# A change to a kernel

A Trainium2 kernel in Tile. Each change is traced through the code before it is run; then its result is given, and at the end why.

## The inputs

The reference program's inputs, by name, type and shape:

~~~text
x: float32 [4, 1024, 1024]
ctx_1024: float32 [4, 1024, 512]
L0_xattn_Wq: float32 [128, 512]
L0_xattn_bq: float32 [128]
L0_xattn_Wk: float32 [128, 512]
L0_xattn_bk: float32 [128]
L0_ffn_gate_w: float32 [8, 1024]
L0_ffn_w1: float32 [8, 704, 1024]
L0_ffn_w2: float32 [8, 1024, 704]
L0_ffn_w3: float32 [8, 704, 1024]
L0_ffn_sw1: float32 [704, 1024]
L0_ffn_sw2: float32 [1024, 704]
L0_ffn_sw3: float32 [704, 1024]
L0_ffn_expert_bias: float32 [8]
~~~

## The kernel

This version passes the check below. Parts that the changes do not touch are left out, as marked.

~~~python
import itertools
from contextlib import ExitStack
import concourse.bass as bass
import concourse.bass_types as bass_types
import concourse.tile as tile
from concourse import mybir
from concourse._compat import with_exitstack
F32 = mybir.dt.float32
BF16 = mybir.dt.bfloat16
I32 = mybir.dt.int32
AF = mybir.ActivationFunctionType
ALU = mybir.AluOpType
AX = mybir.AxisListType
PSUM = bass.MemoryType.PSUM
DRAM = bass.MemoryType.DRAM
P = 128
B, S, D = 4, 1024, 1024
C = 512
T = B * S
NT = T // P
HID = 704
E = 8
KC = D // P
CC = C // P
CH = CC // 2
NF = HID // P
TAIL = HID - NF * P
FC = NF + 1
W13 = 2 * HID
G = 2
SLOT = 512
NQ = SLOT // P
NS = 2 * T // SLOT + E - 1
NJ = T // SLOT
EPS = 1e-5
LEAST = 32
ROW = D + 32
EARLY = 5
_WIDTHS = dict(ident=P, tri=P, ones=P, before=E * E, upto=E * E, region=E, expert=E, full=NJ,
               slot=NS, part=1, token=NT, half=1)
_AT, CONSTS = {}, 0
for _k, _w in _WIDTHS.items():
    _AT[_k] = (CONSTS, CONSTS + _w)
    CONSTS += _w
def _bc(ap, axis, shape):
    return ap.unsqueeze(axis).to_broadcast(shape)
@with_exitstack
def xattn_moe_kernel(ctx: ExitStack, tc: tile.TileContext, x, ctxT, wqT, wkT, bqk, gwT, ebias,
                     w13, w2, w2t, sw13, sw2, sw2t, consts, out):
    nc = tc.nc
    dram = ctx.enter_context(tc.tile_pool(name="dram", bufs=1, space=DRAM))
    w13b = dram.tile([E * P, KC * W13], BF16, name="w13b")
    w2b = dram.tile([E * P, NF * D], BF16, name="w2b")
    w2tb = dram.tile([E * TAIL, D], BF16, name="w2tb")
    xrows = nc.dram_tensor("xrows", (E * T, ROW // 2), I32, kind="Internal").ap()
    x2d = [dram.tile([2 * P, D], F32, name=f"x2d_{i}") for i in range(NT // 2)]
    xtd = dram.tile([NT // 2, P, KC, 2 * P], F32, name="xtd")
    cp = ctx.enter_context(tc.tile_pool(name="cp", bufs=1))
    con = cp.tile([P, CONSTS], F32, name="con")
    def const(k):
        return con[:, _AT[k][0] : _AT[k][1]]
    ident = const("ident")
    trib, onesb = (cp.tile([P, P], BF16, name=f"{k}b") for k in ("tri", "ones"))
    before = const("before").rearrange("p (i j) -> p i j", j=E)
    count = cp.tile([P, NT + 1, E], F32, name="count")
    nc.vector.memset(count[:, 0, :], 0.0)
    li = cp.tile([P, NS, NQ], I32, name="li")
    wi = cp.tile([P, NS], I32, name="wi")
    wti = cp.tile([P, NS], I32, name="wti")
    width = cp.tile([P, NS, 1 + NQ], I32, name="width")
    beyond = cp.tile([P, NS, NQ], I32, name="beyond")
    tokens_of = [cp.tile([P, NQ], I32, name=f"toks_{i}") for i in range(NS)]
    listed = [dram.tile([P, D], BF16, name=f"listed_{i}") for i in range(NS * NQ)]
    xturned = [dram.tile([P, KC, SLOT], BF16, name=f"xturned_{i}") for i in range(NS)]
    places = bass_types.dram_disjoint_views(xrows, 2 * NT)
    transposes = ctx.enter_context(ExitStack())
    ps_t = transposes.enter_context(tc.tile_pool(name="ps_t", bufs=2, space=PSUM))
# ... lines 78 to 80 left out
    def pool(stack, name, bufs=1, side="left"):
        return stack.enter_context(
            tc.tile_pool(name=name, bufs=bufs, side=side, reuse_waits="tile"))
    def whole(ap):
        return ap
    def matmuls(pp, w, xT, blocks=KC, part=whole, start=True):
        for c in range(blocks):
            nc.tensor.matmul(part(pp), w(c), part(xT(c)), start=start and c == 0,
                             stop=c == blocks - 1, skip_group_check=not start)
        return pp
    def upwards(w, xT, hT, bank, hp, tail, n, part=whole, sp=None):
        def of(f):
            return matmuls(next(bank), lambda c: w[:, c, f * P : (f + 1) * P], xT, part=part)
# ... lines 94 to 97 left out
        for f in range(NF):
            pa, pb = of(f), of(NF + f)
            sg = (sp or hp).tile([P, SLOT], F32, tag="sg", name=f"sg_{n}_{f}", bufs=2)
# ... lines 101 to 104 left out
    def block(s):
        cur["xb"] = xb = cps[1].tile([P, 2, KC, 2 * P], F32, tag="xb", name=f"xb_{s}")
        nc.sync.dma_start(xb.rearrange("p u c k -> p u (c k)"),
                          xtd[2 * s : 2 * (s + 1)].rearrange("u p c k -> p u (c k)"))
    def of_two(ap):
        return ap.rearrange("p (u v t) -> p u v t", u=2, v=2)
    def two_tails(pt, hT, hp, n):
        pv, hv = of_two(pt), of_two(hT[:, NF, :])
        st = hp.tile([P, 2, P], F32, tag="st", name=f"st_{n}")
        sv = hp.tile([TAIL, 2, P], F32, tag="sv", name=f"sv_{n}")
        nc.scalar.activation(st[:TAIL], pv[:TAIL, :, 0, :], AF.Silu)
        nc.scalar.activation(st[TAIL:], pv[:TAIL, :, 1, :], AF.Silu)
        nc.scalar.copy(sv, pv[TAIL:, :, 0, :])
        nc.vector.tensor_tensor(hv[:TAIL, :, 0, :], st[:TAIL], sv, ALU.mult)
        nc.vector.tensor_tensor(hv[TAIL:, :, 1, :], st[TAIL:], pv[TAIL:, :, 1, :], ALU.mult)
    def differences(eng, one, a11, a12, a21, a22, low, rows):
        tt = eng.tensor_tensor
        if rows:
            tt(one[0], a21, a22, ALU.add)
            tt(one[1], one[0], a11, ALU.subtract)
            tt(one[2], a12, one[1], ALU.subtract)
            tt(low, a11, a21, ALU.subtract)
        else:
            tt(one[0], a12, a11, ALU.subtract)
            tt(one[1], a22, one[0], ALU.subtract)
            tt(one[2], a21, one[1], ALU.subtract)
            tt(low, a22, a12, ALU.subtract)
    def shared_up(s):
        xb = cur["xb"]
        cur["hT"] = hT = cps[1].tile([P, FC, SLOT], F32, tag="hT", name=f"hTc_{s}")
        return xb, hT
    def first_up(sp):
        xb, hT = shared_up(0)
        return upwards(sw13_sb, lambda c: xb[:, :, c, :], hT,
                       (bank(f"pu_{i}") for i in itertools.count()), cps[1], two_tails, "c0", sp=sp)
    def seven(a, b, pa, pb, pc_, blocks, between):
        a11, a12, a22, s1, s2, s4, s3 = a
        b11, b21, b22, t1, t2, t4, t3 = b
# ... lines 143 to 146 left out
        matmuls(pa, s2, t2, blocks, start=False)
# ... lines 148 to 150 left out
        matmuls(pa, s3, t3, blocks, start=False)
        between(4)
        matmuls(pc_, s4, b22, blocks, start=False)
        between(5)
        matmuls(pa, a22, t4, blocks, start=False)
# ... lines 156 to 159 left out
    HALF, KH, M = KC // 2, NF // 2, NF * P
    SQ = P // 4
    LT = S // P
    with ExitStack() as a:
# ... lines 164 to 172 left out
        def psum(name, bufs):
            return ps_a.enter_context(tc.tile_pool(name=name, bufs=bufs, space=PSUM))
        def pieces(experts):
            for e in experts:
                rows = slice(e * P, (e + 1) * P)
                for c in range(KC):
                    cols = slice(c * W13, (c + 1) * W13)
                    h, c = divmod(c, HALF)
                    src = w13[e * P + c * SQ : e * P + (c + 1) * SQ]
                    nc.gpsimd.dma_start(
                        w13b[rows, cols].rearrange("(j f) n -> j f n", j=4),
                        src.rearrange("f (j h n) -> j h f n", j=4, h=2)[:, h], max_dma_last_dim=8192)
                    yield
                for f in range(NF):
                    cols = slice(f * D, (f + 1) * D)
                    nc.gpsimd.dma_start(w2b[rows, cols], w2[rows, cols], max_dma_last_dim=8192)
                    yield
                tails = slice(e * TAIL, (e + 1) * TAIL)
                nc.gpsimd.dma_start(w2tb[tails, :], w2t[tails, :], max_dma_last_dim=8192)
                yield
        def convert(e):
            for _ in pieces((e,)):
                pass
        converting = pieces(range(EARLY))
        def transposed(dsts, src, n, second=None):
            for h, dst in enumerate(dsts):
                pt = ps_t.tile([P, HALF, P], F32, tag="pt", name=f"pt_{n}_{h}")
                for j in range(HALF):
                    c = h * HALF + j
                    nc.tensor.transpose(pt[:, j, :], src[:, c * P : (c + 1) * P], ident)
                if h and second:
                    nc.vector.tensor_copy(dst, pt)
                else:
                    nc.scalar.copy(dst, pt)
        def statistics(src, n):
            st = sm.tile([P, 2, 6], F32, tag="st", name=f"st_{n}")
            for h in range(2):
                nc.vector.bn_stats(st[:, h, :], src[:, h * 512 : (h + 1) * 512])
            mv = sm.tile([P, 2], F32, tag="mv", name=f"mv_{n}")
            nc.vector.bn_aggr(mv, st.rearrange("p h s -> p (h s)"))
            rn = sm.tile([P, 2], F32, tag="rn", name=f"rn_{n}", bufs=12)
            nc.gpsimd.tensor_scalar(rn[:, :1], mv[:, 1:], EPS, None, ALU.add)
            nc.gpsimd.tensor_tensor(rn[:, :1], rn[:, :1], const("half"), ALU.pow)
            nc.gpsimd.tensor_scalar(rn[:, 1:], mv[:, :1], rn[:, :1], -1.0, ALU.mult, ALU.mult)
            return rn
        qs, ks, aTs, ats, es = {}, {}, {}, {}, {}
        def queries(b):
            qs[b] = p1.tile([P, S], F32, tag="qT", name=f"qT_{b}")
            ks[b] = p1.tile([P, S], F32, tag="kT", name=f"kT_{b}")
            return half_queries(b)
        def to_turn(b):
            aTs[b] = (p3 if b % 2 else p1).tile([P, KC, S], F32, tag="aT", name=f"aT_{b}", bufs=1)
        contexts = {}
        def load_context(b, k, i):
            contexts[k, i] = p1.tile([P, CH, 256], F32, tag=f"ct{i}", name=f"ct_{b}_{k}_{i}", bufs=2)
            nc.sync.dma_start(contexts[k, i],
                              ctxT[b, :, i * CH : (i + 1) * CH, k * 256 : (k + 1) * 256])
        def ask_contexts(b, ks):
            for k, i in itertools.product(ks, range(2)):
                load_context(b, k, i)
        def half_queries(b):
            for h in range(2):
                pq = ps_e.tile([P, 2, 2, 256], F32, tag="pe", name=f"pq_{b}_{h}")
# ... lines 236 to 255 left out
        def energies(b, m):
            es[m] = pe = ps_e.tile([P, 2, 512], F32, tag="pe", name=f"pe_{b}_{m}")
            for h in range(2):
                nc.tensor.matmul(pe[:, h, :], qs[b][:, m * P : (m + 1) * P],
                                 ks[b][:, h * 512 : (h + 1) * 512], start=True, stop=True)
            nm = sm.tile([P, 1], F32, tag="nm", name=f"nm_{b}_{m}")
            nc.vector.tensor_reduce(nm, pe, AX.XY, ALU.max, negate=True)
            return nm
        def softmax(b, m, nm):
            at = p1.tile([P, S], F32, tag="at", name=f"at_{b}_{m}", bufs=2)
            su = sm.tile([P, 1], F32, tag="su", name=f"su_{b}_{m}")
            nc.scalar.activation(at, es.pop(m).rearrange("p h n -> p (h n)"), AF.Exp, bias=nm,
                                 accum_out=su)
            ats[b, m] = at, su
        def scaled(b, m, on_scalar):
            at, su = ats[b, m]
            rc = sm.tile([P, 1], F32, tag="rc", name=f"rc_{b}_{m}")
            nc.vector.reciprocal(rc, su)
            if on_scalar:
                nc.scalar.mul(at, at, rc)
            else:
                nc.vector.tensor_scalar_mul(at, at, rc)
        def turned(b, m, second=None):
            aT = aTs[b][:, :, m * P : (m + 1) * P]
            transposed([aT[:, :HALF], aT[:, HALF:]], ats.pop((b, m))[0], f"a{b}_{m}", second)
        def quarters(b):
            aT = aTs[b]
            return [aT[:, k * HALF : (k + 1) * HALF, h * 512 : (h + 1) * 512]
                    for k, h in ((0, 0), (0, 1), (1, 0), (1, 1))]
        t_sums = {}
        def first_sums(b, part):
            if b not in t_sums:
                t_sums[b] = [p4.tile([P, HALF, 512], F32, tag=f"t{i}", name=f"t{i}_{b}")
                             for i in range(2)]
            cols = slice(part * 256, (part + 1) * 256)
            b11, b12, _, b22 = (q[:, :, cols] for q in quarters(b))
            one, two = (t[:, :, cols] for t in t_sums[b])
            nc.vector.tensor_tensor(one, b12, b11, ALU.subtract)
            nc.vector.tensor_tensor(two, b22, one, ALU.subtract)
        def third_sum(b):
            _, two, four = t_sums[b]
            nc.vector.tensor_tensor(four, quarters(b)[2], two, ALU.subtract)
        def fourth_sum(b):
            b12, b22 = quarters(b)[1::2]
            nc.vector.tensor_tensor(b12, b22, b12, ALU.subtract)
        xin, xqs, xTs, x1s, norms = {}, {}, {}, {}, {}
        def load(g):
            x1 = p2.tile([P, D], F32, tag="x1", name=f"x1_{g}", bufs=7)
            nc.sync.dma_start(x1, x[g * P : (g + 1) * P, :])
            xin[g] = x1
        def load_quarters(g):
            xqs[g] = xq = p4.tile([P, 4, D // 4], F32, tag="xq", name=f"xq_{g}", bufs=2)
            quarters_of(xq, x[g * P : (g + 1) * P, :])
        def quarters_of(dst, src):
            src = src.rearrange("(i a) (j f) -> j a i f", a=SQ, j=4)
            for j in range(4):
                nc.sync.dma_start(dst[j * SQ : (j + 1) * SQ], src[j])
        def tokens(g):
            xTs[g] = [p3.tile([P, HALF, P], F32, tag=f"x{g % 2}{h}", name=f"xT_{g}_{h}",
                              bufs=1 + g % 2 * h)
                      for h in range(2)]
            src = xqs.pop(g).rearrange("p i (h c f) -> p h i c f", h=2, f=SQ)
            for h, dst in enumerate(xTs[g]):
                nc.vector.transpose(dst.rearrange("p c (i a) -> p i c a", a=SQ), src[:, h])
        def first_norm(g):
            x1 = xin.pop(g)
            rn = norms.pop(g)
            nc.scalar.activation(x1, x1, AF.Identity, bias=rn[:, 1:])
            x1s[g] = x1, rn[:, :1]
        def row_sums(g):
            (a11, a12), (a21, a22) = xTs[g], xTs[g + 1]
            one = [p3.tile([P, HALF, P], F32, tag=f"s{i}", name=f"s{i}_{g}", bufs=1)
                   for i in range(3)]
            differences(nc.gpsimd, one, a11, a12, a21, a22, a21, True)
            return a11, a12, a22, *one, a21
        def product(g, b, a, between):
            b11, b12, b21, b22 = quarters(b)
            one, two, four = t_sums[b]
            pa, pb, pc_ = (ps_m.tile([P, 512], F32, tag=k, name=f"{k}_{g}") for k in ("pa", "pb", "pc"))
            adds = ((0, 0, pa), (1, 1, pc_), (0, 1, pa), (0, 0, pb), (1, 1, pa), (0, 1, pc_),
                    (1, 0, pa))
            def then(k):
                v, h, py = adds[k]
                x1, rs = x1s[g + v]
                cols = slice(h * 512, (h + 1) * 512)
                nc.vector.scalar_tensor_tensor(x1[:, cols], py, rs, x1[:, cols], ALU.mult, ALU.add)
                if k == 5:
                    stored(g)
                if k == 6:
                    stored(g + 1)
                between(k)
            seven([lambda c, w=w: w[:, c, :] for w in a],
                  [lambda c, w=w: w[:, c, :] for w in (b11, b21, b22, one, two, four, b12)],
                  pa, pb, pc_, HALF, then)
        def stored(g):
            x1 = x1s[g][0]
            nc.sync.dma_start(x2d[g // 2][g % 2 * P : (g % 2 + 1) * P, :], x1)
            norms[g] = statistics(x1, f"2_{g}")
        ys, ms, xtTs, spreads = {}, {}, {}, {}
        def back(g):
            ys[g] = y = p2.tile([P, 4, D // 4], F32, tag="y", name=f"y_{g}")
            quarters_of(y, x2d[g // 2][g % 2 * P : (g % 2 + 1) * P, :])
        def masked(g):
            ms[g] = m = sm.tile([P, 2, 2, 4], F32, tag="m", name=f"m_{g}", bufs=2)
            for v in range(2):
                nc.vector.tensor_tensor(m[:, v], _bc(quarter, 1, [P, 2, 4]),
                                        _bc(norms[g + v], 2, [P, 2, 4]), ALU.mult)
        def spread(g):
            pt = ps_t.tile([P, 16], F32, tag="pt", name=f"sp_{g}")
            nc.tensor.matmul(pt, fold, ms.pop(g).rearrange("p v r i -> p (v r i)"), start=True,
                             stop=True)
            spreads[g] = sp = sm.tile([P, 2, 2, 4], F32, tag="sp", name=f"sp_{g}", bufs=2)
            nc.vector.tensor_copy(sp.rearrange("p v r i -> p (v r i)"), pt)
        def normed(g):
            v = g % 2
            sp, y = spreads[g - v], ys[g]
            for i in range(4):
                nc.scalar.activation(y[:, i], y[:, i], AF.Identity, bias=sp[:, v, 1, i : i + 1],
                                     scale=sp[:, v, 0, i : i + 1])
        def turn(g):
            v = g % 2
            if v == 0:
                xtTs[g] = p2.tile([P, KC, 2 * P], F32, tag="xtT", name=f"xtT_{g}", bufs=1)
            xtT = xtTs[g - v]
            nc.vector.transpose(
                xtT[:, :, v * P : (v + 1) * P].rearrange("p c (i a) -> p i c a", a=SQ),
                ys.pop(g).rearrange("p i (c f) -> p i c f", f=SQ))
            if v:
                nc.sync.dma_start(xtd[g // 2], xtT)
        def gate_parts(g):
            xtT = xtTs.pop(g)
            gp = ps_t.tile([P, 2 * P], F32, tag="pt", name=f"gp_{g}")
            for r in range(2):
                for j in range(4):
                    nc.tensor.matmul(gp[32 * j : 32 * (j + 1), :], gw_sb[:, 2 * j + r, :],
                                     xtT[:, 2 * j + r, :], start=r == 0, stop=r == 1)
            gs = p2.tile([P, 2 * P], F32, tag="gs", name=f"gs_{g}", bufs=1)
            nc.scalar.copy(gs, gp)
            return gs
        def gate(lg, gs):
            for i in range(G):
                nc.tensor.matmul(lg[:, i, :], gs[:, i * P : (i + 1) * P], sel, start=True, stop=True)
        def exponents(g, lg):
            ex = sm.tile([P, G, E], F32, tag="ex", name=f"ex_{g}")
            nc.scalar.activation(ex, lg, AF.Exp, scale=-1.0)
            return ex
        def route(g, ex):
            full, one = [P, G, E, E], [P, E, E]
            nc.vector.tensor_scalar_add(ex, ex, 1.0)
            sc = sm.tile([P, G, E], F32, tag="sc", name=f"sc_{g}")
            nc.vector.reciprocal(sc, ex)
            sb = sm.tile([P, G, E], F32, tag="sb", name=f"sb_{g}")
            nc.vector.tensor_tensor(sb, sc, _bc(eb_sb, 1, [P, G, E]), ALU.add)
            gt = sm.tile(full, F32, tag="gt", name=f"gt_{g}", bufs=2)
            eq = sm.tile(full, F32, tag="eq", name=f"eq_{g}", bufs=2)
# ... lines 411 to 416 left out
            place = sm.tile([P, G, E], F32, tag="place", name=f"place_{g}")
            nc.vector.tensor_reduce(place, gt, AX.X, ALU.add)
            mask = sm.tile([P, G, E], BF16, tag="mask", name=f"mask_{g}")
            nc.vector.tensor_single_scalar(mask, place, 2.0, ALU.is_lt)
            ss = sm.tile([P, 2, G], F32, tag="ss", name=f"ss_{g}")
            ohs = []
            for k in range(2):
                oh = sm.tile([P, G, E], F32, tag="oh", name=f"oh_{g}_{k}", bufs=4)
                nc.vector.tensor_single_scalar(oh, place, float(k), ALU.is_equal)
                ps = sm.tile([P, G, E], F32, tag="prs", name=f"prs_{g}_{k}")
# ... lines 427 to 430 left out
        def counts(pc_, mask):
            for i, w in enumerate((trib, onesb)):
                nc.tensor.matmul(pc_[:, i].rearrange("p g e -> p (g e)"), w,
                                 mask.rearrange("p g e -> p (g e)"), start=True, stop=True)
        def lists_of(g, pc_, ohs):
# ... lines 436 to 439 left out
            rank = sm.tile([P, G, E], F32, tag="rank", name=f"rank_{g}")
            nc.vector.tensor_tensor(rank, count[:, tiles, :], pc_[:, 0], ALU.add)
            at = sm.tile([P, G, E], F32, tag="rat", name=f"rat_{g}")
            nc.vector.tensor_tensor(at, rank, _bc(const("region"), 1, [P, G, E]), ALU.add)
            tois = []
            for k in range(2):
                pr = sm.tile([P, G, E], F32, tag="pr", name=f"pr_{g}_{k}")
                nc.vector.tensor_tensor(pr, ohs[k], at, ALU.mult)
                to = sm.tile([P, G], F32, tag="to", name=f"to_{g}_{k}")
                nc.vector.tensor_reduce(to, pr, AX.X, ALU.add)
                toi = sm.tile([P, G], I32, tag="toi", name=f"toi_{g}_{k}", bufs=4)
# ... lines 451 to 453 left out
        def weights_of(g, ss):
            made = []
            for i in range(G):
                w = sm.tile([P, 2, 2], F32, tag="w", name=f"w_{g}_{i}", bufs=4)
                nc.vector.tensor_tensor(w, _bc(norms.pop(g + i), 2, [P, 2, 2]),
                                        _bc(ss[:, :, i], 1, [P, 2, 2]), ALU.mult)
                rr = p2.tile([P, 2, ROW], BF16, tag="rr", name=f"rr_{g}_{i}")
                nc.gpsimd.tensor_copy(
                    rr[:, :, D:].bitcast(I32),
                    _bc(const("token")[:, g + i : g + i + 1], 1, [P, 2, (ROW - D) // 2]))
                made.append((w, rr))
            return made
        def weighted(g, w, rr):
            x2 = x1s.pop(g)[0]
            for k in range(2):
                nc.scalar.activation(rr[:, k, :D], x2, AF.Identity, bias=w[:, 1, k : k + 1],
                                     scale=w[:, 0, k : k + 1])
        def scatter(g, tois, rrs):
            for i in range(G):
                for k in range(2):
                    nc.gpsimd.indirect_dma_start(
                        out=places[2 * (g + i) + k],
                        out_offset=bass.IndirectOffsetOnAxis(ap=tois[k][:, i : i + 1], axis=0),
                        in_=rrs[i][1][:, k, :].bitcast(I32), in_offset=None)
        def features(dst, src, blocks):
            n = len(blocks)
            for j in range(4):
                h, c = divmod(blocks[0], HALF)
                nc.sync.dma_start(
                    dst(slice(j * SQ, (j + 1) * SQ), slice(blocks[0], blocks[0] + n)),
                    src[c * SQ : (c + n) * SQ, 2 * j + h, :].rearrange("(c f) n -> f c n", f=SQ))
        wq_sb, wk_sb = ([wp.tile([P, CH, P], F32, name=f"{n}{i}_sb") for i in range(2)]
# ... lines 486 to 491 left out
        bqk_sb = wp.tile([P, 2], F32, name="bqk_sb")
# ... lines 493 to 498 left out
        with tc.manual_schedule(engines=vector_scalar | {mybir.EngineType.SP}):
            ps_e = psum("ps_e", 3)
            for dst, k in ((trib, "tri"), (onesb, "ones")):
                nc.vector.tensor_copy(dst, const(k))
            halves = queries(0)
            next(halves)
# ... lines 505 to 508 left out
            gw_sb = wp.tile([P, KC, 32], F32, name="gw_sb")
# ... lines 510 to 512 left out
            fold = wp.tile([P, P], F32, name="fold")
# ... lines 514 to 518 left out
            quarter = wp.tile([P, 4], F32, name="quarter")
            nc.vector.tensor_reduce(quarter, ident.rearrange("p (j r) -> p j r", j=4), AX.X, ALU.add)
            eb_sb = wp.tile([P, E], F32, name="eb_sb")
# ... lines 522 to 556 left out
            for p in range(NT // 2):
# ... lines 558 to 560 left out
                if g == NT - LT:
                    attention.close()
                    cps.append(pool(shared, "c0"))
                    sw13_sb = cps[0].tile([P, KC, W13], F32, name="sw13_sb")
                def weights_block(c):
                    features(lambda j, c: sw13_sb[j, c], sw13, range(c, c + 1))
                nms = {}
                last = i + 2 == LT and b + 2 < B
                def looked(m):
                    if ahead:
                        nms[m] = energies(b + 1, m)
                def softened(m):
                    if ahead:
                        softmax(b + 1, m, nms[m])
# ... lines 575 to 579 left out
                if i == 0:
                    t_sums[b].append(p3.tile([P, HALF, 512], F32, tag="t4", name=f"t4_{b}", bufs=1))
                def between(k):
                    if 0 < k < NQ + 2:
                        next(converting, None)
                    if k == 0:
# ... lines 586 to 592 left out
                        if p:
                            masked(g - 2)
                        if g + 2 < NT:
                            load(g + 2)
                            load_quarters(g + 2)
                            load_quarters(g + 3)
                    elif k == 1:
                        if p:
                            spread(g - 2)
# ... lines 602 to 610 left out
                    elif k == 2:
                        looked(i + 1)
                        if p > 1:
                            mask, ss, ohs = routing.pop(g - 4)
                            pc_ = ps_s.tile([P, 2, G, E], F32, tag="lg", name=f"pc_{g}")
                            counts(pc_, mask)
                            listing[g - 4] = pc_, ohs
                        softened(i + 1)
                        if p:
                            normed(g - 2)
                        if g + 2 < NT:
                            if i + 4 == LT and b + 2 < B:
                                ask_contexts(b + 2, (0, 1))
                            norms[g + 2] = statistics(xin[g + 2], f"1_{g + 2}")
                        if g + 2 == NT:
                            two_sums.close()
                            cps.append(pool(shared, "c3"))
# ... lines 628 to 671 left out
                    elif k == 6:
                        if p:
                            lg = ps_s.tile([P, G, E], F32, tag="lg", name=f"lg_{g}")
# ... lines 675 to 687 left out
            pc = ctx.enter_context(tc.tile_pool(name="pc", bufs=6, space=PSUM))
            def bank(n):
                return pc.tile([P, 512], F32, tag="pc", name=n)
            c2 = pool(shared, "c2")
            sw2_sb = c2.tile([P, NF, D], F32, name="sw2_sb")
            nc.sync.dma_start(sw2_sb, sw2)
            sw2t_sb = c2.tile([P, D], F32, name="sw2t_sb")
            for k in range(2):
                nc.sync.dma_start(sw2t_sb[k * TAIL : (k + 1) * TAIL], sw2t)
            vs = [c2.tile([P, KH, 512], F32, name=f"vs{i}") for i in range(3)]
            cw = pool(sums, "cw")
            ws = [cw.tile([P, HALF, M], F32, name=f"ws{i}") for i in range(2)]
# ... lines 700 to 704 left out
            def to_lists(g, name, mask, ohs, rrs):
                pc_ = bank(name)[:, : 2 * G * E].rearrange("p (i g e) -> p i g e", i=2, g=G)
                counts(pc_, mask)
                tois = lists_of(g, pc_, ohs)
                for v in range(G):
                    weighted(g + v, *rrs[v])
                scatter(g, tois, rrs)
# ... lines 712 to 731 left out
            for _ in ups:
                pass
    def gather(dst, src, idx, **bound):
        nc.gpsimd.indirect_dma_start(out=dst, out_offset=None, in_=src,
                                     in_offset=bass.IndirectOffsetOnAxis(ap=idx, axis=0), **bound)
    bps = []
    def tables(tb):
        n = count[:, NT, :]
        def summed(dst, shape, in0, in1, op, name):
            pr = tb.tile([P, NT * E], F32, tag="s", name=f"s_{name}")
            a, b = shape[1:]
            pr = pr[:, : a * b].rearrange("p (a b) -> p a b", b=b)
            nc.vector.tensor_tensor(pr, in0, in1, op)
            nc.vector.tensor_reduce(dst, pr, AX.X, ALU.add)
        def small(name, shape=(P, E)):
            return tb.tile(list(shape), F32, name=name)
        tt, ts = nc.vector.tensor_tensor, nc.vector.tensor_scalar
        steps = small("steps", (P, NT))
        ts(steps, const("token"), const("part"), None, ALU.subtract)
        blocks, nsl = small("blocks"), small("nsl")
        summed(blocks, [P, E, NT], _bc(n, 2, [P, E, NT]), _bc(steps, 1, [P, E, NT]), ALU.is_gt,
               "blocks")
        summed(nsl, [P, E, NJ], _bc(n, 2, [P, E, NJ]), _bc(const("full"), 1, [P, E, NJ]), ALU.is_gt,
               "nsl")
        yield
        load_, most, prior = small("load"), small("most", (P, 1)), small("prior")
        pairs_, left = small("pairs", (P, E, E)), small("left", (P, 1))
        for _ in range(E - 1):
            nc.vector.tensor_scalar_max(load_, nsl, 1.0)
            nc.vector.reciprocal(load_, load_)
            tt(load_, load_, blocks, ALU.mult)
            nc.vector.tensor_reduce(most, load_, AX.X, ALU.max)
            ts(load_, load_, most, None, ALU.is_ge)
# ... lines 765 to 787 left out
        sl = tb.tile([P, NS], F32, name="sl")
        nc.vector.tensor_scalar_min(sl, const("slot"), last)
        sh = [P, NS, E]
        es = tb.tile([P, NS], F32, name="es")
        summed(es, sh, _bc(sl, 2, sh), _bc(ends, 1, sh), ALU.is_ge, "es")
        oh = tb.tile(sh, F32, name="ohs")
        nc.vector.tensor_tensor(oh, _bc(es, 2, sh), _bc(const("expert"), 1, sh), ALU.is_equal)
        first = tb.tile([P, NS], F32, name="first")
        summed(first, sh, oh, _bc(starts, 1, sh), ALU.mult, "first")
        nth = tb.tile([P, NS], F32, name="nth")
        nc.vector.tensor_tensor(nth, sl, first, ALU.subtract)
        yield
        cap, at = small("cap", (P, NS)), small("at", (P, NS))
        summed(cap, sh, oh, _bc(each, 1, sh), ALU.mult, "cap")
        nc.vector.tensor_scalar_mul(cap, cap, float(P))
        tt(at, nth, cap, ALU.mult)
        place0 = small("place0", (P, NS))
        nc.vector.scalar_tensor_tensor(place0, es, float(T), at, ALU.mult, ALU.add)
        sq = [P, NS, NQ]
        places0 = small("places0", sq)
        tt(places0, _bc(place0, 2, sq), _bc(const("token")[:, :NQ], 1, sq), ALU.add)
        yield
        held = small("held", (P, NS - 2))
        tt(held, es[:, 2:], es[:, :-2], ALU.is_equal)
        twice = tb.tile([P, 1], F32, name="twice")
        nc.vector.tensor_scalar(twice, const("part"), float(TAIL), -float(TAIL), ALU.is_ge, ALU.mult)
        nc.vector.tensor_tensor(twice, twice, const("part"), ALU.add)
        for dst, many, row in ((wi, P, const("part")), (wti, TAIL, twice)):
            wf = tb.tile([P, NS], F32, name=f"wf{many}")
# ... lines 817 to 821 left out
        rows_n = tb.tile([P, NS], F32, name="rows_n")
        summed(rows_n, sh, oh, _bc(n, 1, sh), ALU.mult, "rows_n")
        tt(rows_n, rows_n, at, ALU.subtract)
        tt(rows_n, rows_n, cap, ALU.min)
        real = tb.tile([P, NS], F32, name="real")
        nc.vector.tensor_tensor(real, const("slot"), sl, ALU.is_equal)
        nc.vector.tensor_tensor(rows_n, rows_n, real, ALU.mult)
        wide = tb.tile([P, NS, 1 + NQ], F32, name="wide")
        nc.vector.tensor_scalar(wide[:, :, 0], rows_n, float(LEAST), float(SLOT), ALU.max, ALU.min)
        for q in range(NQ):
            nc.vector.tensor_scalar(wide[:, :, 1 + q], rows_n, float(q * P), 512.0 - LEAST,
                                    ALU.is_gt, ALU.mult)
        nc.vector.tensor_scalar_add(wide[:, :, 1:], wide[:, :, 1:], float(LEAST))
        nc.vector.tensor_copy(width, wide)
        over = tb.tile([P, NS, NQ], F32, name="over")
        sh = [P, NS, NQ]
        nc.vector.tensor_tensor(over, _bc(const("token")[:, :NQ], 1, sh), _bc(rows_n, 2, sh),
                                ALU.is_ge)
        base, off = small("base", (P, 1)), small("off", sq)
        nc.vector.tensor_scalar_mul(base, es[:, :1], float(T))
        nc.vector.scalar_tensor_tensor(off, places0, base, over, ALU.subtract, ALU.mult)
        tt(places0, places0, off, ALU.subtract)
        nc.vector.tensor_copy(li, places0)
        nc.vector.tensor_scalar_mul(over, over, float(T))
        nc.vector.tensor_copy(beyond, over)
    weights, slots = [], {}
    def fetch_up(s):
        bp = bps[s % 2]
        if s < 2:
            weights.append((bp.tile([P, KC, W13], BF16, name=f"w13_{s}"),
                            bp.tile([P, NF, D], BF16, name=f"w2_{s}"),
                            bp.tile([P, D], BF16, name=f"w2t_{s}")))
        gather(weights[s % 2][0].rearrange("p c n -> p (c n)"), w13b, wi[:, s : s + 1],
               bounds_check=E * P - 1, oob_is_err=False)
    def fetch_down(s):
        gather(weights[s % 2][1].rearrange("p f d -> p (f d)"), w2b, wi[:, s : s + 1],
               bounds_check=E * P - 1, oob_is_err=False)
        gather(weights[s % 2][2], w2tb, wti[:, s : s + 1], bounds_check=E * TAIL - 1,
               oob_is_err=False)
    def fetch_turned(s):
        slots[s] = bt.tile([P, KC, SLOT], BF16, tag="xT", name=f"xTb_{s}")
        nc.sync.dma_start(slots[s], xturned[s])
    def widths(s):
        pe = nc.tensor
        for k in range(1 + NQ):
            many = pe.value_load(width[:1, s, k : k + 1], min_val=LEAST, max_val=SLOT)
            shape = pe.shape_register(k + (1 + NQ) * (s % 2))
            pe.move_shape([shape], [[(1, many)]])
            yield lambda ap, shape=shape: ap.shape_from_register(shape)
    with shared, tc.manual_schedule(engines=vector_scalar | {mybir.EngineType.SP}):
        c1 = pool(ctx, "c1", 1, "right")
        sx = pool(sums, "sx", 1, "right")
        ws.append(sx.tile([P, HALF, M], F32, name="ws2"))
        def up(s):
# ... lines 876 to 878 left out
            for f in range(NF):
# ... lines 880 to 886 left out
                one, two, five = (c1.tile([P, 256], F32, tag=k, name=f"{k}_{s}_{f}", bufs=n)
# ... lines 888 to 914 left out
        def hidden_sums(s):
            hv = cur["hT"][:, : 2 * KH, :].rearrange("p k (u v t) -> p k u v t", u=2, v=2)
            hs = [c1.tile([P, KH, 2, P], F32, tag=f"hs{i}", name=f"hs{i}_{s}") for i in range(4)]
            for u in range(2):
                differences(nc.vector, [h[:, :, u] for h in hs[:3]], hv[:, :KH, u, 0],
                            hv[:, KH:, u, 0], hv[:, :KH, u, 1], hv[:, KH:, u, 1], hs[3][:, :, u],
                            True)
            cur["hs"] = hs
        x2s = {}
        def rows_of(s, u):
            return slice((2 * s + u) * 2 * P, (2 * s + u + 1) * 2 * P)
        def residuals(s):
            for u in range(2):
                x2s[u] = c1.tile([P, 2, D], F32, tag="x2", name=f"x2c_{s}_{u}", bufs=2)
                nc.sync.dma_start(x2s[u], x2d[2 * s + u].rearrange("(v p) d -> p v d", v=2))
        def turns():
            blocks = list(itertools.product(range(NS), range(NQ)))
            gathered, quartered, half = {}, {}, {}
            def ask(n):
                s, q = blocks[n]
                gathered[n] = xg = tr.tile([P, ROW], BF16, tag="xg", name=f"xgt_{n}", bufs=3)
                gather(xg.bitcast(I32), xrows, li[:, s, q : q + 1])
            def listed_out(n):
                s, q = blocks[n]
                xg = gathered.pop(n)
                nc.sync.dma_start(listed[n], xg[:, :D])
                nc.vector.tensor_tensor(tokens_of[s][:, q : q + 1], xg[:, D : D + 2].bitcast(I32),
                                        beyond[:, s, q : q + 1], ALU.bitwise_or)
            def quarters_in(n):
                quartered[n] = xq = tr.tile([P, 4, D // 4], BF16, tag="xq", name=f"xqt_{n}", bufs=3)
                quarters_of(xq, listed[n])
            def turn_block(n):
                s, q = blocks[n]
                h, v = divmod(q, 2)
                if v == 0:
                    half[s, h] = tr.tile([P, KC, 2 * P], BF16, tag="xh", name=f"xh_{n}", bufs=1)
                xh = half[s, h]
                nc.vector.transpose(
                    xh[:, :, v * P : (v + 1) * P].rearrange("p c (i a) -> p i c a", a=SQ),
                    quartered.pop(n).rearrange("p i (c f) -> p i c f", f=SQ))
                if v:
                    nc.sync.dma_start(xturned[s][:, :, h * 2 * P : (h + 1) * 2 * P],
                                      half.pop((s, h)))
            steps = turn_block, quarters_in, listed_out, ask
            for t in range(len(blocks) + 6):
                for step, behind in zip(steps, (6, 4, 2, 0)):
                    if 0 <= t - behind < len(blocks):
                        step(t - behind)
                yield
        def down_pair(s, u, more=None):
            hT, hs = cur["hT"], cur["hs"]
            x2 = x2s.pop(u)
            r = rows_of(s, u)
            t0, t1 = (slice((2 * u + v) * P, (2 * u + v + 1) * P) for v in range(2))
            h0, h1 = slice(0, 512), slice(512, 1024)
            a = [lambda c, k=k, t=t: hT[:, k * KH + c, t] for k, t in ((0, t0), (1, t0), (1, t1))]
            a += [lambda c, h=h: h[:, c, u, :] for h in hs]
            b = [lambda c, v=v: v[:, c] for v in (v11, v21, v22, *vs, v12)]
            pa, pb, pc_, pd = (bank(f"q{k}_{s}_{u}") for k in "abcd")
            def rest(py, t, h, start=False):
                nc.tensor.matmul(py, hT[:, NF - 1, t], sw2_sb[:, NF - 1, h], start=start, stop=True,
                                 skip_group_check=not start)
            def tails(*both):
                for k, (py, t, h) in enumerate(both):
                    k = slice(k * TAIL, (k + 1) * TAIL)
                    nc.tensor.matmul(py, hT[k, NF, t], sw2t_sb[k, h], start=False, stop=True,
                                     skip_group_check=True)
            def add(v, h, py):
                nc.vector.tensor_tensor(x2[:, v, h], x2[:, v, h], py, ALU.add)
            def between(k):
                if k == 0:
                    add(0, h0, pa)
                elif k == 1:
                    add(1, h1, pc_)
                    rest(pd, t1, h1, True)
                elif k == 2:
                    add(0, h1, pa)
                elif k == 3:
                    rest(pb, t0, h0)
                elif k == 4:
                    add(1, h1, pa)
                elif k == 5:
                    rest(pc_, t0, h1)
                    tails((pb, t0, h0), (pd, t1, h1))
                    add(0, h0, pb)
                    add(1, h1, pd)
                else:
                    rest(pa, t1, h0)
                    tails((pc_, t0, h1), (pa, t1, h0))
                    add(0, h1, pc_)
                    add(1, h0, pa)
                if s > 1 and k == 3:
                    next(turning, None)
                if more:
                    more(k)
            seven(a, b, pa, pb, pc_, KH, between)
            nc.sync.dma_start(out[r, :].rearrange("(v p) d -> p v d", v=2), x2)
        def kept_bank():
            banks.append(bank(f"bank{len(banks)}"))
            nc.vector.memset(banks[-1], 0.0)
        def last_steps(k):
            if k == NQ:
                for _ in range(2):
                    kept_bank()
        banks = []
        tb = ExitStack()
# ... lines 1021 to 1023 left out
        for s in range(NJ):
# ... lines 1025 to 1050 left out
            if s + 1 < NJ:
                xb = cur["xb"]
                cur["xs"] = xs = [sx.tile([P, HALF, 2 * P], F32, tag=f"xs{i}", name=f"xs{i}_{s}")
# ... lines 1054 to 1068 left out
    def slot_tails(pt, hT, hp, n):
        st = hp.tile([P, SLOT], F32, tag="st", name=f"st_{n}")
        sv = hp.tile([TAIL, SLOT], F32, tag="sv", name=f"sv_{n}")
        nc.scalar.activation(st[:TAIL], pt[:TAIL], AF.Silu)
        nc.scalar.activation(st[TAIL:, P : 2 * P], pt[:TAIL, P : 2 * P], AF.Silu)
        nc.scalar.copy(sv, pt[TAIL:])
        nc.vector.tensor_tensor(hT[:TAIL, NF, :], st[:TAIL], sv, ALU.mult)
        nc.vector.tensor_tensor(hT[TAIL:, NF, P : 2 * P], st[TAIL:, P : 2 * P],
                                pt[TAIL:, P : 2 * P], ALU.mult)
    def down_tails(pys, hT, wt):
        for h in range(2):
            for q in range(2):
                k = slice(q * TAIL, (q + 1) * TAIL)
                nc.tensor.matmul(pys[q][h], hT[k, NF, q * P : (q + 1) * P],
                                 wt[k, h * 512 : (h + 1) * 512], start=True, stop=True)
    def down(py, h, hT, q, w, wt, part):
        toks, cols = slice(q * P, (q + 1) * P), slice(h * 512, (h + 1) * 512)
        if q > 1:
            nc.tensor.matmul(part(py), hT[:, NF, toks], part(wt[:, cols]), start=True, stop=False)
        for f in range(NF):
            nc.tensor.matmul(part(py), hT[:, f, toks], part(w[:, f, cols]), start=False,
                             stop=f == NF - 1, skip_group_check=q < 2)
    hiddens = [bx.tile([P, FC, SLOT], BF16, name=f"hTb_{i}", bufs=1) for i in range(2)]
# ... lines 1092 to 1096 left out
    for s in range(NS):
        parts = nextparts
        w13_s, w2_s, w2t_s = weights[s % 2]
        xT, toks = slots.pop(s), tokens_of[s]
# ... lines 1101 to 1109 left out
        yt = bx.tile([P, NQ, D], F32, tag="yt", name=f"yt_{s}")
# ... lines 1111 to 1125 left out
        if s:
            for one, other in itertools.product(adds[s], adds[s - 1]):
                tc.add_manual_dep(one, other.name, mybir.DependencyInfo(
# ... lines 1129 to 1133 left out
    def put(k, v):
        c[:, _AT[k][0] : _AT[k][1]] = v
# ... lines 1136 to 1151 left out
    def up(w1, w3):
        a, b = np.swapaxes(w1, -1, -2), np.swapaxes(w3, -1, -2)
        m = NF * P
        w = np.concatenate([a[..., :m], b[..., :m], a[..., m:], b[..., m:]], -1)
        return np.swapaxes(w.reshape(*w.shape[:-2], KC, P, W13), -3, -2)
    def down(w2):
        w = np.swapaxes(w2, -1, -2)
        head = w[..., : NF * P, :]
        return np.swapaxes(head.reshape(*w.shape[:-2], NF, P, D), -3, -2), w[..., NF * P :, :]
    def split(w):
        return w.T.reshape(w.shape[1] // P, P, w.shape[0]).transpose(1, 0, 2)
# ... lines 1163 to 1181 left out
def kernel(**inputs):
# ... lines 1183 to 1189 left out
    for name, a in _inputs(_np, inputs).items():
        arrays[f"in_{name}_dram"] = a
        args.append(nc.dram_tensor(f"in_{name}_dram", a.shape, _mybir.dt.from_np(a.dtype),
                                   kind="ExternalInput").ap())
    args.append(nc.dram_tensor("out_0_dram", (T, D), F32, kind="ExternalOutput").ap())
# ... lines 1195 to 1199 left out
~~~

## The check

Each version is built for the chip and then run in the instruction-level simulator with its race detector on. The run must end, and the outputs must be finite and agree with the reference within bounds. A version can fail by a data race, a semaphore race, a deadlock, NaN or inf, wrong values, a read of memory that it has not written, or a refusal by the build. The simulator fills memory that was never written with NaN and refuses most reads of bytes that still belong to an earlier tile. Tile gives a tile its slot at its first write; tiles of one tag take their slots in the order in which the code first writes them, while other ready work may be reordered; a deadlock over slots is found when the kernel is built.

## Change 1, to the kernel above

~~~diff
--- before.py
+++ after.py
@@ -64,13 +64,12 @@
     before = const("before").rearrange("p (i j) -> p i j", j=E)
     count = cp.tile([P, NT + 1, E], F32, name="count")
     nc.vector.memset(count[:, 0, :], 0.0)
-    li = cp.tile([P, NS, NQ], I32, name="li")
+    firsts = cp.tile([P, NS], I32, name="firsts")
     wi = cp.tile([P, NS], I32, name="wi")
     wti = cp.tile([P, NS], I32, name="wti")
     width = cp.tile([P, NS, 1 + NQ], I32, name="width")
     beyond = cp.tile([P, NS, NQ], I32, name="beyond")
     tokens_of = [cp.tile([P, NQ], I32, name=f"toks_{i}") for i in range(NS)]
-    listed = [dram.tile([P, D], BF16, name=f"listed_{i}") for i in range(NS * NQ)]
     xturned = [dram.tile([P, KC, SLOT], BF16, name=f"xturned_{i}") for i in range(NS)]
     places = bass_types.dram_disjoint_views(xrows, 2 * NT)
     transposes = ctx.enter_context(ExitStack())
@@ -177,11 +176,7 @@
                 rows = slice(e * P, (e + 1) * P)
                 for c in range(KC):
                     cols = slice(c * W13, (c + 1) * W13)
-                    h, c = divmod(c, HALF)
-                    src = w13[e * P + c * SQ : e * P + (c + 1) * SQ]
-                    nc.gpsimd.dma_start(
-                        w13b[rows, cols].rearrange("(j f) n -> j f n", j=4),
-                        src.rearrange("f (j h n) -> j h f n", j=4, h=2)[:, h], max_dma_last_dim=8192)
+                    nc.gpsimd.dma_start(w13b[rows, cols], w13[rows, cols], max_dma_last_dim=8192)
                     yield
                 for f in range(NF):
                     cols = slice(f * D, (f + 1) * D)
@@ -466,8 +461,9 @@
         def weighted(g, w, rr):
             x2 = x1s.pop(g)[0]
             for k in range(2):
-                nc.scalar.activation(rr[:, k, :D], x2, AF.Identity, bias=w[:, 1, k : k + 1],
-                                     scale=w[:, 0, k : k + 1])
+                nc.scalar.activation(rr[:, k, :D].rearrange("p (j c f) -> p j c f", j=4, f=SQ),
+                                     x2.rearrange("p (c j f) -> p j c f", j=4, f=SQ), AF.Identity,
+                                     bias=w[:, 1, k : k + 1], scale=w[:, 0, k : k + 1])
         def scatter(g, tois, rrs):
             for i in range(G):
                 for k in range(2):
@@ -597,8 +593,6 @@
                             load_quarters(g + 2)
                             load_quarters(g + 3)
                     elif k == 1:
-                        if p:
-                            spread(g - 2)
                         if ahead:
                             scaled(b + 1, i, on_scalar=True)
                         if i == 0:
@@ -617,6 +611,7 @@
                             listing[g - 4] = pc_, ohs
                         softened(i + 1)
                         if p:
+                            spread(g - 2)
                             normed(g - 2)
                         if g + 2 < NT:
                             if i + 4 == LT and b + 2 < B:
@@ -803,9 +798,8 @@
         tt(at, nth, cap, ALU.mult)
         place0 = small("place0", (P, NS))
         nc.vector.scalar_tensor_tensor(place0, es, float(T), at, ALU.mult, ALU.add)
-        sq = [P, NS, NQ]
-        places0 = small("places0", sq)
-        tt(places0, _bc(place0, 2, sq), _bc(const("token")[:, :NQ], 1, sq), ALU.add)
+        nc.vector.tensor_scalar_min(place0, place0, float(E * T - SLOT))
+        nc.vector.tensor_copy(firsts, place0)
         yield
         held = small("held", (P, NS - 2))
         tt(held, es[:, 2:], es[:, :-2], ALU.is_equal)
@@ -837,11 +831,6 @@
         sh = [P, NS, NQ]
         nc.vector.tensor_tensor(over, _bc(const("token")[:, :NQ], 1, sh), _bc(rows_n, 2, sh),
                                 ALU.is_ge)
-        base, off = small("base", (P, 1)), small("off", sq)
-        nc.vector.tensor_scalar_mul(base, es[:, :1], float(T))
-        nc.vector.scalar_tensor_tensor(off, places0, base, over, ALU.subtract, ALU.mult)
-        tt(places0, places0, off, ALU.subtract)
-        nc.vector.tensor_copy(li, places0)
         nc.vector.tensor_scalar_mul(over, over, float(T))
         nc.vector.tensor_copy(beyond, over)
     weights, slots = [], {}
@@ -928,24 +917,27 @@
                 x2s[u] = c1.tile([P, 2, D], F32, tag="x2", name=f"x2c_{s}_{u}", bufs=2)
                 nc.sync.dma_start(x2s[u], x2d[2 * s + u].rearrange("(v p) d -> p v d", v=2))
         def turns():
-            blocks = list(itertools.product(range(NS), range(NQ)))
-            gathered, quartered, half = {}, {}, {}
-            def ask(n):
-                s, q = blocks[n]
-                gathered[n] = xg = tr.tile([P, ROW], BF16, tag="xg", name=f"xgt_{n}", bufs=3)
-                gather(xg.bitcast(I32), xrows, li[:, s, q : q + 1])
-            def listed_out(n):
-                s, q = blocks[n]
-                xg = gathered.pop(n)
-                nc.sync.dma_start(listed[n], xg[:, :D])
-                nc.vector.tensor_tensor(tokens_of[s][:, q : q + 1], xg[:, D : D + 2].bitcast(I32),
-                                        beyond[:, s, q : q + 1], ALU.bitwise_or)
+            quartered, half, rows = {}, {}, {}
+            def first_of(s):
+                first = nc.sync.value_load(firsts[:1, s : s + 1], min_val=0,
+                                           max_val=E * T - SLOT)
+                rows[s] = xrows[bass.ds(first, SLOT)]
+                tk = tr.tile([P, NQ], I32, tag="tk", name=f"tk_{s}", bufs=2)
+                nc.sync.dma_start(tk, rows[s][:, D // 2].rearrange("(q p) -> p q", p=P))
+                return tk
             def quarters_in(n):
-                quartered[n] = xq = tr.tile([P, 4, D // 4], BF16, tag="xq", name=f"xqt_{n}", bufs=3)
-                quarters_of(xq, listed[n])
+                s, q = divmod(n, NQ)
+                if q == 0:
+                    rows[s] = first_of(s), rows[s]
+                quartered[n] = xq = tr.tile([P, 4, D // 4], BF16, tag="xq", name=f"xqt_{n}", bufs=5)
+                quarters_of(xq, rows[s][1][q * P : (q + 1) * P].bitcast(BF16)[:, :D])
             def turn_block(n):
-                s, q = blocks[n]
+                s, q = divmod(n, NQ)
                 h, v = divmod(q, 2)
+                if q == 0:
+                    toks, tk = tokens_of[s], rows.pop(s)[0]
+                    nc.vector.tensor_single_scalar(tk, tk, T - 1, ALU.bitwise_and)
+                    nc.vector.tensor_tensor(toks, tk, beyond[:, s], ALU.bitwise_or)
                 if v == 0:
                     half[s, h] = tr.tile([P, KC, 2 * P], BF16, tag="xh", name=f"xh_{n}", bufs=1)
                 xh = half[s, h]
@@ -955,10 +947,10 @@
                 if v:
                     nc.sync.dma_start(xturned[s][:, :, h * 2 * P : (h + 1) * 2 * P],
                                       half.pop((s, h)))
-            steps = turn_block, quarters_in, listed_out, ask
-            for t in range(len(blocks) + 6):
-                for step, behind in zip(steps, (6, 4, 2, 0)):
-                    if 0 <= t - behind < len(blocks):
+            steps = turn_block, quarters_in
+            for t in range(NS * NQ + 4):
+                for step, behind in zip(steps, (4, 0)):
+                    if 0 <= t - behind < NS * NQ:
                         step(t - behind)
                 yield
         def down_pair(s, u, more=None):
~~~

### Trace

1. The hunks, in order.
- `li` [P, NS, NQ] becomes `firsts` [P, NS] I32. The DRAM tiles `listed` go.
- `pieces`: `w13b` is now a straight cast copy of `w13`.
- `weighted`: the ACT write of `rr` permutes columns.
- `spread(g - 2)` moves from k == 1 to k == 2. It touches tag `pt` in `ps_t` and tag `sp`.
- `tables`: `place0` is clamped to `E * T - SLOT` and copied to `firsts`. `places0`, `base` and `off` go.
- `turns`: the indirect gather and the trip through `listed` go. SP loads a register from `firsts`, and DMAs read `xrows[bass.ds(first, SLOT)]` directly. Tag `tk` is new (bufs=2), `xq` goes from 3 to 5 bufs, and `xg` goes. The lags become 4 and 0.

2. Does the new weight order match the new row order? `weighted` writes column j*256 + c*32 + f from feature c*128 + j*32 + f. `quarters_of` puts row i*32+a, columns j*256.., on partition j*32+a. The 32x32 transpose leaves column j*256 + c*32 + f on partition j*32+f, chunk c. That position therefore holds feature c*128 + (j*32+f). Host `up` reshapes to (KC, P, W13) and swaps, so partition p of chunk c is feature c*128+p. With p = j*32+f they agree. In the old code the rows were plain, and the DMA put feature j*256 + (4h+c)*32 + f at chunk 4h+c, which is the matching permutation. Both sides changed together, and the old permutation is not applied twice.

3. Is the ACT operand legal? Input `p j c f` has strides 32, 128, 1 with counts 4, 8, 32, and the output is contiguous with the same shape. That is partition plus three free dims, inside the 4-D layout. `to_lists` calls the same `weighted`, so late groups are permuted too.

4. Does moving `spread` break an order? `masked(g - 2)` writes `ms` at k == 0, `spread` reads it at k == 2, and `normed(g - 2)` follows on the next line. The `pt` slot is released by the `tensor_copy` inside `spread`. Lines 602 to 610 (k == 1) are left out. In the printed lines only `normed` reads `spreads`, and its printed call comes after the move. No slot cycle appears.

5. Is the Python bookkeeping of `turns` sound? At t=0, `quarters_in(0)` evaluates `first_of(0)`, which sets `rows[0]`, and the tuple then reads it. At t=1,2,3, `rows[0][1]` is used. At t=4, `turn_block(0)` runs first and pops `rows[0]`, then `quarters_in(4)` opens slot 1. A middle trip, t=48, turns block 44 (s=11, q=0) and loads block 48. The last trip, t=95, turns block 91 (s=22, q=3). `xq` has five slots for at most four waiting plus one new, and `tk` has two for one live. Neither gives a cycle.

6. Does the space grow? `xg` cost 3 × 2112 = 6336 bytes. The two added `xq` slots cost 4096 and `tk` is tiny. The pool does not grow.

7. Are the token numbers right? I32 column `D // 2` = 512 is the first int of `rr[:, :, D:]`, where `weights_of` writes the token. The new `bitwise_and` with 4095 keeps a real token, and `beyond` ORs in 4096 for surplus rows. A garbage token becomes something in 4096..8191, outside the T tokens. The DMA for `tk` moves 512 runs of 4 bytes, which is slow but addresses rows q*128+p correctly.

8. Is the register value ordered? `firsts` is written by VectorE in `tables`, and `value_load` on SP reads that tile, so a RAW edge holds. `xrows` keeps one name for the `places` writes and the dynamic reads. The Trainium skill's "DMA: Bandwidth & Descriptors" requires the first DMA's completion semaphore before a dependent read. The tracker generates such waits from accesses to the same tensor, as it had to for the old gather.

9. Does the clamp shift real rows? It acts only when es=7 and at > 3584. For a row to be real, expert 7 must then hold more than 3584 tokens. Average load is 8192/8 = 1024. This is possible in principle but not for ordinary routing.

10. Who writes every byte that the contiguous read covers? `scatter` writes 2*T = 8192 rows in all, those at region + rank. Expert e therefore has rows e*4096 .. e*4096+n-1 written and nothing after. `turns` reads 23 × 512 = 11776 rows. Even with no slot overlapping another, at least 3584 of these are not written rows of that expert. With n = 1030 and cap = 384, the third slot starts at 768 and holds 262 real rows, and rows 262..511 of the slot, i.e. expert rows 1030..1279, are never written by any printed line. `xrows` is a plain Internal tensor, and no printed line fills it.

11. Did the old code also read them? `over` was 1 for every surplus position, and `off = (places0 - base) * over` sent it to `base`, the first row of the first slot's expert, which a scatter writes. The diff deletes exactly these lines. Clamping `place0` guards only the end of the tensor, not unwritten rows.

12. Does anything downstream skip the unwritten rows before they are read? `quarters_in` loads all 128 rows of every block unconditionally, through `bitcast(BF16)`. `turn_block` then runs `nc.vector.transpose` over the whole tile and stores all of `xturned`. The widths limit only the later matmuls, to max(rows_n, 32) columns. The masks on `tk` protect the destination token, not the feature data. So unwritten bytes, NaN in the simulator, are read by the DMA as bf16.

13. Could it reach the output? Each token is a separate column in the up product and a separate row in the down product, and surplus rows get a token of at least 4096. A slot with fewer than 32 rows still multiplies 32 columns, but those rows appear to be dropped at the final scatter. The output values may well stay correct. The fault is the read itself.

14. Weighing. The weight and row permutations, the slot counts and the token masks hold. The clamp is a remote risk. The unwritten rows are read on every schedule and with any routing, because 11776 exceeds 8192. The forecast is a failure on the read of never-written rows of `xrows` by `quarters_in` (also by the `tk` load). The same fault could be reported as NaN. The remaining doubt is whether such bytes in an Internal DRAM tensor are objected to when every result made from them is discarded.

Verdict before the run: it reads memory that it has not written, or goes out of bounds (chance of passing: 40 in 100).

### Result

The version read memory that it had not written, or went out of bounds.

~~~text
RuntimeError: Attempt to read data for DRAM tensor xrows accessed memory that's partially uninitialized
~~~

## Trying a fix

Steps 10 to 12 found this fault: the partially uninitialized DRAM tensor `xrows` is the one `quarters_in` and `first_of` read in whole runs of `SLOT` rows. The repair must give every row finite bytes before the scatters; one early fill covers any slot start.

~~~diff
--- before.py
+++ after.py
@@ -497,4 +497,8 @@
             for dst, k in ((trib, "tri"), (onesb, "ones")):
                 nc.vector.tensor_copy(dst, const(k))
+            for e in range(E):
+                nc.sync.dma_start(
+                    xrows[e * T : (e + 1) * T].rearrange("(n p) d -> p n d", p=P),
+                    _bc(con[:, : ROW // 2].bitcast(I32), 1, [P, T // P, ROW // 2]))
             halves = queries(0)
             next(halves)
~~~

Eight DMAs write all 32768 rows from the first 528 of the 593 columns of `con`, so no SBUF is added, and the 512 feature words per row are finite as bf16. Surplus token words stay masked. The risks are the order between these writes to `xrows` and the scatters through `places`, which rests on the tracking the old gather relied on, a load of `con` in left-out lines, and a later fault in the dynamic reads. Chance of passing: 70 in 100.

The patched version passed the check.

The run confirms that writing all 32768 rows before the reads removes the refusal in the simulator; nothing ran on a chip. The patch likely only quiets the check: it fills surplus rows whose results appear to be discarded, and leaves the work on real rows as it was. The order against the scatters is needed, since both write the same rows. The cost is eight more DMAs on SP's queue before the first `queries` work. "in whole runs of `SLOT` rows" is false of `quarters_in`: each call reads `P`. "must give every row finite bytes before the scatters" is too strong: only the rows that a window can reach need a writer, and it has to come before the read. Finiteness of `con` guesses at left-out lines. The clamp on `place0` remains to mend.

## Why change 1 failed

The deciding rule, that never-written bytes of a plain Internal DRAM tensor may as a rule not be read by a DMA even when every result made from them is discarded, comes from the checker's refusal. Before the change, the redirect of surplus positions to a row that a scatter had written protected the read. On a chip stale bytes would be read. Transposes and matmuls keep each token apart, and surplus tokens are marked as before, so likely only the checker objects; the final scatter is left out.

The trace in hindsight. Steps 10 to 12 decided it. Step 14's reason is false in "with any routing, because 11776 exceeds 8192", since the two totals alone do not prove it: slots can overlap, and slots past the last repeat it through `tensor_scalar_min(sl, const("slot"), last)`. If every count were a nonzero multiple of 512 and every slot full, every window would be written; whether the left-out lines that share out the slots allow this is not shown. The result settles step 14's doubt: the checker objects at the DRAM read. Step 10's "Even" is wrong for the same reason: its bound of 3584 needs slots that do not overlap or repeat. Step 12's `max(rows_n, 32)` describes only the first width of a slot; the other `NQ` widths are 512 or 32. Step 10's cap of 384 and step 13's dropping of surplus rows rest on left-out lines. Step 9's clamp risk is still in the patched version: were expert 7 to hold more than 3584 tokens, a window could start earlier than its slot, out of step with `beyond`. The passing run does not show that this case was met.

To carry over. When an indexed gather becomes a fixed-length contiguous read, check that every row of the longest window has a writer, including rows the old index redirected. Masking the results later does not make the read itself legal in this checker.
